# A change to a kernel

A Trainium2 kernel in Tile. Each change is traced through the code before it is run; then its result is given, and at the end why.

## The inputs

From the reference program:

~~~python
kernel_name = 'mk_seq_postln_d1_jaxref_r4_92fd38'
_drawn_inputs = setup_inputs
def setup_inputs(seed: int=0):
    np.random.seed(seed)
    _w = jnp.asarray
    def _L0_attn_setup():
        import jax, jax.numpy as jnp
        import numpy as np
        EMBED_DIM = 256
        PROJ_DIM = 64
        key = jax.random.key(seed)
        kx, kq, kk = jax.random.split(key, 3)
        x = jax.random.normal(kx, (8, 1024, EMBED_DIM), dtype=jnp.float32)
        scale = 1.0 / PROJ_DIM ** 0.5
        q_proj = jax.random.normal(kq, (EMBED_DIM, PROJ_DIM), dtype=jnp.float32) * scale
        k_proj = jax.random.normal(kk, (EMBED_DIM, PROJ_DIM), dtype=jnp.float32) * scale
        return {'x': x, 'q_proj': q_proj, 'k_proj': k_proj}
    _L0_attn_in = _L0_attn_setup()
    def _L0_ffn_setup():
        import jax, jax.numpy as jnp
        import numpy as np
        B, S, D, H, E, F, K = (2, 256, 256, 16, 8, 1024, 2)
        EPS = 1e-05
        def _layernorm(x, g, b):
            mu = jnp.mean(x, axis=-1, keepdims=True)
            var = jnp.mean(jnp.square(x - mu), axis=-1, keepdims=True)
            return (x - mu) * jax.lax.rsqrt(var + EPS) * g + b
        key = jax.random.key(seed)
        ks = jax.random.split(key, 12)
        w = lambda k, shape: jax.random.normal(k, shape, dtype=jnp.float32) * 0.02
        return {'x': jax.random.normal(ks[0], (B, S, D), dtype=jnp.float32), 'ln1_g': jnp.ones((D,), jnp.float32), 'ln1_b': jnp.zeros((D,), jnp.float32), 'ln2_g': jnp.ones((D,), jnp.float32), 'ln2_b': jnp.zeros((D,), jnp.float32), 'Wq': w(ks[1], (D, D)), 'Wk': w(ks[2], (D, D)), 'Wv': w(ks[3], (D, D)), 'Wo': w(ks[4], (D, D)), 'Wg': w(ks[5], (D, E)), 'W1': w(ks[6], (E, D, F)), 'b1': jnp.zeros((E, F), jnp.float32), 'W2': w(ks[7], (E, F, D)), 'b2': jnp.zeros((E, D), jnp.float32)}
    _L0_ffn_in = _L0_ffn_setup()
    _d = {'L0_attn_x': _L0_attn_in['x'], 'L0_attn_q_proj': _L0_attn_in['q_proj'], 'L0_attn_k_proj': _L0_attn_in['k_proj'], 'L0_ffn_ln1_g': _L0_ffn_in['ln1_g'], 'L0_ffn_ln1_b': _L0_ffn_in['ln1_b'], 'L0_ffn_ln2_g': _L0_ffn_in['ln2_g'], 'L0_ffn_ln2_b': _L0_ffn_in['ln2_b'], 'L0_ffn_Wq': _L0_ffn_in['Wq'], 'L0_ffn_Wk': _L0_ffn_in['Wk'], 'L0_ffn_Wv': _L0_ffn_in['Wv'], 'L0_ffn_Wo': _L0_ffn_in['Wo'], 'L0_ffn_Wg': _L0_ffn_in['Wg'], 'L0_ffn_W1': _L0_ffn_in['W1'], 'L0_ffn_b1': _L0_ffn_in['b1'], 'L0_ffn_W2': _L0_ffn_in['W2'], 'L0_ffn_b2': _L0_ffn_in['b2']}
    _x0 = _d['L0_attn_x']
    _d['L0_attn_x'] = jax.random.normal(jax.random.fold_in(jax.random.key(seed), 1), (1, 4096, 256), dtype=_x0.dtype)
    del _x0
    return _d
def setup_inputs(seed=0):
    import zlib
    import numpy as np
    out = dict(_drawn_inputs(seed))
    spreads = {'L0_ffn_ln1_g': (1.0, 0.6),
     'L0_ffn_ln1_b': (0.0, 0.8),
     'L0_ffn_ln2_g': (1.0, 0.6),
     'L0_ffn_ln2_b': (0.0, 0.409),
     'L0_ffn_b1': (0.0, 0.618),
     'L0_ffn_b2': (0.0, 0.1)}
    factors = {'L0_ffn_Wq': 8.0, 'L0_ffn_Wk': 8.0}
    for name, (base, spread) in spreads.items():
        noise = np.random.default_rng([zlib.crc32(name.encode()), seed]).standard_normal(out[name].shape)
        drawn = base * np.exp(spread * noise) if base else spread * noise
        out[name] = jnp.asarray(drawn.astype(out[name].dtype))
    for name, factor in factors.items():
        out[name] = (out[name] * factor).astype(out[name].dtype)
    return out
~~~

## The kernel

This version passes the check below. Parts that the changes do not touch are left out, as marked.

~~~python
from collections import deque
from contextlib import ExitStack
import concourse.bass as bass
import concourse.tile as tile
from concourse import mybir
from concourse.bass import ds
from concourse.masks import make_identity
from concourse._compat import with_exitstack
F32 = mybir.dt.float32
F16 = mybir.dt.float16
I32 = mybir.dt.int32
U32 = mybir.dt.uint32
AF = mybir.ActivationFunctionType
ALU = mybir.AluOpType
AX = mybir.AxisListType
# ... lines 16 to 38 left out
):
    nc = tc.nc
    P = 128
    N, D = x.shape
    NT = N // P
    CH = 512
    NC = N // CH
    TPC = CH // P
    H, DH = 16, 16
    NP = H // 2
    NG = 4
    E = wg.shape[1]
    F = w1.shape[2]
    FT = F // P
    KD = D // P
    LR = q_proj.shape[1]
    EPS = 1e-5
    MS = 32768.0
    VW = DH + 1
    BLK = 256
# ... lines 59 to 65 stand in the diff
    qh_d = dram.tile([2, P, N], F16, name="qh_d")
    ql_d = dram.tile([2, P, N], F16, name="ql_d")
    kh_d = dram.tile([2, P, N], F16, name="kh_d")
    kl_d = dram.tile([2, P, N], F16, name="kl_d")
    x2_d = dram.tile([N, D], F32, name="x2_d")
    list_d = dram.tile([NLIST, 1], I32, name="list_d")
    y_d = dram.tile([2 * N, D], F32, name="y_d")
    w1s_d = dram.tile([E, 2, P, KD, F], F16, name="w1s_d")
    w2s_d = dram.tile([E, 2, P, FT, D], F16, name="w2s_d")
    sc_d = dram.tile([E, P, KD + FT], F32, name="sc_d")
    ident = cp.tile([P, P], F32, name="ident")
    make_identity(nc, ident)
    ident16 = cp.tile([P, P], F16, name="ident16")
    nc.vector.tensor_copy(ident16, ident)
# ... lines 80 to 95 left out
    lnp = cp.tile([P, 4, KD], F32, name="lnp")
    wo_sb = cp.tile([P, KD, D], F32, name="wo_sb")
    wg_sb = cp.tile([P, KD, E], F32, name="wg_sb")
    wts = cp.tile([P, NT, 2], F32, name="wts")
    mainst = ExitStack()
    mp = mainst.enter_context(tc.tile_pool(name="mp", bufs=1))
    xs = cp.tile([P, NT, D], F32, name="xs")
    ks = mp.tile([P, NP, N], F16, name="ks")
    vs = mp.tile([P, NT, H * VW + 16], F32, name="vs")
    qsz = [mp.tile([P, 4, CH], F16, name=f"qsz{i}") for i in range(4)]
# ... lines 106 to 108 left out
    czero = mp.tile([2, CH], F16, name="czero")
    nc.vector.memset(czero, 0.0)
    smp = mainst.enter_context(tc.tile_pool(name="smp", bufs=2))
    ps1st = ExitStack()
    def rstd(dst, var):
# ... lines 114 to 128 stand in the diff
    nc.vector.memset(ckst, 0.0)
    nc.vector.memset(ckst[0:2, :], 1.0)
    nc.vector.memset(ckst[0:1, :], MS)
    qkp = wp.tile([P, KD, 2 * LR], F32, name="qkp")
    wq_sb = wp.tile([P, KD, D], F32, name="wq_sb")
    wk_sb = wp.tile([P, KD, D], F32, name="wk_sb")
    wv_sb = wp.tile([P, KD, D], F32, name="wv_sb")
    for t, src in ((qkp[:, :, :LR], q_proj), (qkp[:, :, LR:], k_proj)):
        nc.sync.dma_start(t, src.rearrange("(c p) n -> p c n", p=P))
    for c in range(NC):
        nc.sync.dma_start(
            xs[:, c * TPC : (c + 1) * TPC, :],
            x[c * CH : (c + 1) * CH, :].rearrange("(j p) d -> p j d", p=P),
        )
    for t, src in ((wq_sb, wq), (wk_sb, wk), (wv_sb, wv), (wo_sb, wo), (wg_sb, wg)):
        nc.sync.dma_start(t, src.rearrange("(c p) n -> p c n", p=P))
    for hd in range(2):
        for p in range(NP):
            nc.sync.dma_start(
                ks[64 * hd + 48 : 64 * hd + 64, p, :].rearrange("r (c n) -> r c n", n=CH),
                ckst.unsqueeze(1).to_broadcast([16, N // CH, CH]),
            )
    for i, t in enumerate((ln1_g, ln1_b, ln2_g, ln2_b)):
        nc.sync.dma_start(lnp[:, i, :], t)
    qkT = wp.tile([P, N], F32, name="qkT")
    kv_sb = wp.tile([LR, D + 1], F32, name="kv_sb")
    nc.vector.memset(kv_sb[:, D : D + 1], 1.0)
# ... lines 156 to 163 stand in the diff
                for j in range(TPC):
                    nc.tensor.transpose(
                        pt[:, j * P : (j + 1) * P], xs[:, c * TPC + j, kt * P : (kt + 1) * P], ident
                    )
                if kt == 0:
                    nc.vector.tensor_copy(xT[:, kt, :], pt)
                else:
                    nc.scalar.copy(xT[:, kt, :], pt)
            pq = a1p.tile([P, CH], F32, name="pq")
            for kt in range(KD):
                nc.tensor.matmul(pq, qkp[:, kt, :], xT[:, kt, :], start=(kt == 0), stop=(kt == KD - 1))
            nc.scalar.activation(qkT[:, c * CH : (c + 1) * CH], pq, AF.Exp)
            pk = a1p.tile([P, TPC, LR], F32, name="pk", bufs=1)
            for j in range(TPC):
                t = c * TPC + j
                nc.tensor.transpose(pk[:, j, :], qkT[LR:, t * P : (t + 1) * P], ident[LR:, LR:])
            kpr = a1.tile([P, TPC, LR], F32, name="kpr")
            nc.vector.tensor_copy(kpr, pk)
            for j in range(TPC):
                nc.tensor.matmul(
                    pkv, kpr[:, j, :], xs[:, c * TPC + j, :],
# ... lines 185 to 213 stand in the diff
    a2pst = ExitStack()
    a2p = a2pst.enter_context(tc.tile_pool(name="a2p", bufs=1, space=PSUM))
    def load_q(G):
        qc, g = divmod(G, NG)
        dst = qsz[G % 4].rearrange("p (a b) n -> p a b n", b=2)
        for hd in range(2):
            for r0, src in ((0, qh_d), (16, ql_d), (32, qh_d)):
                nc.sync.dma_start(
                    dst[64 * hd + r0 : 64 * hd + r0 + 16, :, hd, :],
                    src[hd, 32 * g : 32 * g + 32, qc * CH : (qc + 1) * CH].rearrange(
# ... lines 224 to 226 left out
            nc.sync.dma_start(
                dst[64 * hd + 48 : 64 * hd + 50, :, hd, :],
                czero.unsqueeze(1).to_broadcast([2, 2, CH]),
            )
    mxs = {}
    def s1_tile(G, hq, kc):
        hl, qt = divmod(hq, TPC)
        if G not in mxs:
            mxs[G] = smp.tile([P, 16, 8], F32, name="mx")
        pr = 2 * (G % NG) + hl // 2
        s1 = ps1.tile([P, CH], F32, name="s1")
        nc.tensor.matmul(
            s1, qsz[G % 4][:, hl, qt * P : (qt + 1) * P], ks[:, pr, kc * CH : (kc + 1) * CH],
            start=True, stop=True,
        )
        nc.vector.tensor_reduce(mxs[G][:, hq, kc : kc + 1], s1, AX.X, ALU.max)
    fst = {}
    def front_a(c):
        xc = xs[:, c * TPC : (c + 1) * TPC, :]
        f = fst[c] = {
            "mv": a2.tile([P, 2, TPC, 2], F32, name="mv", bufs=3),
            "rs": a2.tile([P, 2, TPC], F32, name="rs", bufs=3),
            "nb": a2.tile([P, 2, TPC], F32, name="nb", bufs=3),
            "bs": a2.tile([P, 2, TPC, 6], F32, name="bs", bufs=3),
# ... lines 251 to 274 left out
    def norm(f, i, dst, src):
        rs, nb = f["rs"][:, i, :], f["nb"][:, i, :]
        nc.vector.scalar_tensor_tensor(nb, f["mv"][:, i, :, 0], -1.0, rs, ALU.mult, ALU.mult)
# ... lines 278 to 281 left out
    def front_b(c):
        xc = xs[:, c * TPC : (c + 1) * TPC, :]
# ... lines 284 to 292 left out
        f["xh"] = a2.tile([P, TPC, D], F32, name="xh")
        norm(f, 1, f["xh"], xc)
        yield
    def front_t(c):
        xh = fst.pop(c)["xh"]
        hT = a2.tile([P, KD, CH], F32, name="hT")
        hTs[c] = hT
        for kt in range(KD):
# ... lines 301 to 307 left out
    def back(c):
        hT = hTs.pop(c)
        for w, scale, hi_d, lo_d in ((wk_sb, kscale, kh_d, kl_d), (wq_sb, qscale, qh_d, ql_d)):
            for hd in range(2):
# ... lines 312 to 318 left out
                lo = stg.tile([P, CH], F16, name="lo")
# ... lines 320 to 337 left out
        for i in range(2):
            pv = a2p.tile([P, 2, D], F32, name="pp", bufs=3)
# ... lines 340 to 345 left out
            for j in range(2):
                nc.scalar.copy(
# ... lines 348 to 350 left out
            yield
    hTs = {}
    NS1 = NGRP * 32 * 4
    att = ExitStack()
# ... lines 355 to 361 stand in the diff
            nc.vector.tensor_reduce(
                mm.rearrange("p (q b) a -> p a b q", b=2),
                mx.rearrange("p (a b q) k -> p a b q k", a=2, b=2), AX.X, ALU.max,
            )
            pk = smp.tile([P, 2 * TPC, 2, 2], F16, name="pkm")
            res = smp.tile([P, 2 * TPC, 2], F32, name="resm")
            nc.vector.tensor_scalar(pk[:, :, 0, :], mm, -1.0 / MS, None, ALU.mult)
            nc.vector.scalar_tensor_tensor(res, pk[:, :, 0, :], MS, mm, ALU.mult, ALU.add)
            nc.vector.tensor_scalar(pk[:, :, 1, :], res, -1.0, None, ALU.mult)
            yield
            bank = misc()
            pm = bank.bitcast(F16)
# ... lines 374 to 377 left out
            st = smp.tile([8, CH], F16, name="mst")
            nc.scalar.copy(st, pm[:8, :CH])
            msc = dram.tile([8, CH], F16, name="msc", bufs=2)
            nc.sync.dma_start(msc, st)
            dst = qsz[G % 4].rearrange("p (a b) n -> p a b n", b=2)
            for hd in range(2):
                nc.sync.dma_start(
                    dst[64 * hd + 48 : 64 * hd + 50, :, hd, :],
# ... lines 386 to 391 stand in the diff
        chain = deque()
        def run_fill():
# ... lines 394 to 404 stand in the diff
                "B": front_b(i - 1) if 1 <= i <= NC else iter(()),
                "T": front_t(i - 2) if 2 <= i < NC + 2 else iter(()),
                "K": back(i - 2) if 2 <= i < NC + 2 else iter(()),
            }
            s1q = deque((hq, i - 3) for hq in range(16)) if i >= 3 else deque()
            for n, step in enumerate("TABKAKBAKKBKK"):
                next(gen[step], None)
                for _ in range(1 + (n in (0, 5, 9))):
                    if s1q:
# ... lines 414 to 426 stand in the diff
            run_fill()
        pha.close()
        pp = att.enter_context(tc.tile_pool(name="pp", bufs=10))
        cx = att.enter_context(tc.tile_pool(name="cx", bufs=2))
        pts = {}
        ctxs = {}
        def emit_s2(T, j):
            G, kt = divmod(T, 32)
            pr = 2 * (G % NG) + j // 2
            r0 = 64 * (j % 2)
            s2 = ps2.tile([P, CH], F32, name="s2")
            nc.tensor.matmul(
                s2, ks[r0 : r0 + 50, pr, kt * P : (kt + 1) * P], qsz[G % 4][r0 : r0 + 50, j, :],
                start=True, stop=True,
            )
            p = pp.tile([P, CH], F32, name="p")
            nc.scalar.activation(p, s2, AF.Exp)
            pts[T, j] = p
        def emit_av(T):
            if T < 0:
                return
            G, kt = divmod(T, 32)
            bank = banks[G % 2]
            for j in range(4):
                h = 4 * (G % NG) + j
                nc.tensor.matmul(
                    bank[32 * j : 32 * j + 32, :], vs[:, kt, h * VW : h * VW + 32], pts.pop((T, j)),
                    start=(kt == 0), stop=(kt == 31), tile_position=(0, 32 * j),
                )
# ... lines 456 to 464 stand in the diff
            if g == 0:
                ctxs[qc] = cx.tile([P, TPC, D], F32, name="ctxs")
            bank = misc()
            for qt in range(TPC):
                nc.tensor.transpose(bank[:, qt * P : (qt + 1) * P], avs[:, qt * P : (qt + 1) * P], ident)
            pt = bank.rearrange("p (a c) -> p a c", c=32)
            rc = cx.tile([P, 16], F32, name="rc")
            nc.vector.reciprocal(rc, pt[:, :, DH])
            dst = ctxs[qc][:, :, g * 64 : g * 64 + 64].rearrange("p q (h d) -> p q h d", d=DH)
            for qt in range(TPC):
                nc.vector.tensor_tensor(
# ... lines 476 to 551 stand in the diff
            pr = cx.tile([P, TPC, E], F32, name="pr")
            nc.scalar.activation(pr, lg, AF.Exp)
            yield
            nc.vector.tensor_reduce(s4, pr, AX.X, ALU.add)
            nc.vector.reciprocal(s4, s4)
            nc.vector.tensor_tensor(pr, pr, s4.unsqueeze(2).to_broadcast([P, TPC, E]), ALU.mult)
            m8 = cx.tile([P, TPC, 8], F32, name="m8")
            i8 = cx.tile([P, TPC, 8], U32, name="i8")
            for j in range(TPC):
                nc.vector.max_with_indices(m8[:, j, :], i8[:, j, :], pr[:, j, :])
            yield
            nc.vector.tensor_reduce(s4, m8[:, :, 0:2], AX.X, ALU.add)
            nc.vector.reciprocal(s4, s4)
            nc.vector.tensor_tensor(
                wts[:, qc * TPC : (qc + 1) * TPC, :], m8[:, :, 0:2],
                s4.unsqueeze(2).to_broadcast([P, TPC, 2]), ALU.mult,
# ... lines 568 to 576 left out
            bank = misc()
            Af = A.rearrange("p a e -> p (a e)")
            W = TPC * 2 * E
            nc.tensor.matmul(bank[:, :W], tri, Af, start=True, stop=True)
            nc.tensor.matmul(bank[:, W : 2 * W], ones, Af, start=True, stop=True)
            base = cx.tile([P, TPC * 2, E], F32, name="base")
            tot = bank[:, W : 2 * W].rearrange("p (a e) -> p a e", e=E)
            nc.vector.tensor_copy(base[:, 0, :], off)
            for a in range(1, TPC * 2):
                nc.vector.tensor_tensor(base[:, a, :], base[:, a - 1, :], tot[:, a - 1, :], ALU.add)
            nc.vector.tensor_tensor(off, base[:, TPC * 2 - 1, :], tot[:, TPC * 2 - 1, :], ALU.add)
            nc.vector.tensor_tensor(base, base, bank[:, :W].rearrange("p (a e) -> p a e", e=E), ALU.add)
            nc.vector.tensor_tensor(base, base, A, ALU.mult)
            sl = cx.tile([P, TPC * 2], F32, name="sl")
            nc.vector.tensor_reduce(sl, base, AX.X, ALU.add)
            sli = cx.tile([P, TPC * 2], I32, name="sli")
            nc.vector.tensor_copy(sli, sl)
            yield
# ... lines 595 to 604 stand in the diff
                sc = cx.tile([P, KD + FT], F32, name="sc", bufs=1)
                dn = cx.tile([P, KD + FT], F32, name="dn", bufs=1)
                for u in range(4):
# ... lines 608 to 614 stand in the diff
                    else:
                        f0 = 4 * (u - KD)
                        nc.sync.dma_start(
                            wf.rearrange("p (c d) -> p c d", d=D),
# ... lines 619 to 642 stand in the diff
                    for part, t in ((0, hi), (1, lo)):
                        if u < KD:
                            nc.sync.dma_start(w1s_d[e, part, :, u, :], t)
                        else:
                            nc.sync.dma_start(
                                w2s_d[e, part, :, f0 : f0 + 4, :], t.rearrange("p (c d) -> p c d", d=D)
                            )
                    yield
                nc.sync.dma_start(sc_d[e], sc)
                yield
        bg = split_gen()
        padt = cx.tile([P, NLIST // P], I32, name="padt", bufs=1)
        nc.vector.memset(padt, PAD_CODE)
        nc.sync.dma_start(list_d.rearrange("(p n) o -> p (n o)", p=P), padt)
        NSTEP = NGRP * 32
        for T in range(NSTEP + 2):
            cur[0] = T
            emit_av(T - 2)
            def s1():
                nonlocal s1i
                if s1i < NS1:
                    emit_s1(s1i)
                    s1i += 1
                    if s1i % 128 == 0:
                        mgens.append(m_gen(s1i // 128 - 1))
# ... lines 668 to 674 left out
                emit_s2(T, 2)
                emit_s2(T, 3)
            s1()
            run_fill()
            if T >= 32 and T % 2 == 0:
# ... lines 680 to 686 stand in the diff
    ps1st.close()
    mainst.close()
    NDB = NBLK - E
    eb = cp.tile([1, 2, NDB], I32, name="eb")
    with tc.tile_pool(name="pl", bufs=1) as pl:
        cnt = pl.tile([1, E], F32, name="cnt")
        nc.vector.scalar_tensor_tensor(cnt, iota8[0:1, :], -float(N), off[0:1, :], ALU.mult, ALU.add)
        ci = pl.tile([1, E], I32, name="ci")
        nc.vector.tensor_scalar(ci, cnt, float(BLK - 1), None, ALU.add)
        nc.vector.tensor_scalar(ci, ci, BLK.bit_length() - 1, None, ALU.logical_shift_right)
        nb = pl.tile([1, E], F32, name="nb")
        nc.vector.tensor_scalar(nb, ci, 1.0, 1.0, ALU.max, ALU.subtract)
        cum = pl.tile([1, E], F32, name="cum")
        nc.vector.tensor_copy(cum[:, 0:1], nb[:, 0:1])
        for e in range(1, E):
            nc.vector.tensor_tensor(cum[:, e : e + 1], cum[:, e - 1 : e], nb[:, e : e + 1], ALU.add)
        bi_i = pl.tile([1, NDB], I32, name="bi_i")
# ... lines 704 to 712 left out
        nc.vector.tensor_reduce(ef, le, AX.X, ALU.add)
        nc.vector.tensor_tensor(le, le, nb.unsqueeze(1).to_broadcast(sh), ALU.mult)
        ex = pl.tile([1, NDB], F32, name="ex")
        nc.vector.tensor_reduce(ex, le, AX.X, ALU.add)
        nc.vector.tensor_tensor(ex, bi, ex, ALU.subtract)
        nc.vector.tensor_scalar(ex, ex, 1.0, float(BLK), ALU.add, ALU.mult)
        dm = pl.tile([1, NDB], F32, name="dm")
        nc.vector.tensor_scalar(dm, ef, float(E) - 0.5, None, ALU.is_lt)
        nc.vector.tensor_tensor(ex, ex, dm, ALU.mult)
        row = pl.tile([1, NDB], F32, name="row")
        nc.vector.scalar_tensor_tensor(row, ef, float(N), ex, ALU.mult, ALU.add)
        nc.vector.tensor_copy(eb[:, 0, :], row)
        nc.vector.tensor_scalar(ef, ef, float(E - 1), None, ALU.min)
        nc.vector.tensor_copy(eb[:, 1, :], ef)
    with (
        tc.tile_pool(name="mo", bufs=2) as mo,
        tc.tile_pool(name="mop", bufs=2, space=PSUM) as mop,
# ... lines 730 to 737 stand in the diff
                i = b - E
# ... lines 739 to 752 stand in the diff
        def moe_gather(b):
            s = blk[b]
            gi = mo.tile([P, 2], I32, name="gi", bufs=3)
            nc.vector.tensor_scalar(gi, s["lt"], 1, None, ALU.logical_shift_right)
            nc.vector.tensor_scalar(gi, gi, N - 1, None, ALU.min)
            s["xg"] = mo.tile([P, 2, D], F32, name="xg", bufs=3)
            for j in range(2):
                nc.gpsimd.indirect_dma_start(
                    out=s["xg"][:, j, :], out_offset=None, in_=x2_d,
# ... lines 762 to 764 left out
            for i in range(2):
                nc.vector.tensor_tensor(s["gb"][:, i, :], lnp[:, 2 + i, :], s["sc"][:, :KD], ALU.mult)
        def moe_x(b):
            s = blk[b]
# ... lines 769 to 775 left out
            s["xh"] = mo.tile([P, KD, BLK], F16, name="xhi")
            s["xl"] = mo.tile([P, KD, BLK], F16, name="xlo")
            for kt in range(KD):
                for dst in (s["xh"], xf):
                    nc.scalar.activation(
                        dst[:, kt, :], pt[:, kt, :], AF.Identity,
                        bias=s["gb"][:, 1, kt : kt + 1], scale=s["gb"][:, 0, kt : kt + 1],
# ... lines 783 to 813 left out
        def moe_down(b):
            s = blk.pop(b)
            w = s["w2"].rearrange("p h (c d) -> p h c d", c=FT)
            py = mop.tile([P, 2, D], F32, name="py", bufs=2)
            for j in range(2):
                ops = [(hw, f, m) for f in range(FT) for hw, m in ((0, "hh"), (1, "hh"), (0, "hl"))]
                for n, (hw, f, m) in enumerate(ops):
# ... lines 821 to 824 left out
                    if n % 12 == 11:
                        yield
            yt = mo.tile([P, 2, D], F32, name="yt")
            nc.vector.tensor_tensor(yt, py, s["b2"].unsqueeze(1).to_broadcast([P, 2, D]), ALU.add)
            for j in range(2):
                nc.gpsimd.indirect_dma_start(
                    out=y_d, out_offset=bass.IndirectOffsetOnAxis(ap=s["lt"][:, j : j + 1], axis=0),
                    in_=yt[:, j, :], in_offset=None, bounds_check=2 * N - 1, oob_is_err=False,
                )
# ... lines 834 to 844 stand in the diff
            down = moe_down(b - 1) if b >= 1 else iter(())
            for n in range(5):
                next(up, None)
                if n == 1 and b + 1 < NBLK:
                    moe_x(b + 1)
# ... lines 850 to 878 stand in the diff
    a = {k: _np.asarray(v) for k, v in inputs.items()}
    def cols(v):
        return v.reshape(2, 128).T
    def heads(w):
# ... lines 883 to 903 left out
def kernel(**inputs):
# ... lines 905 to 910 left out
    for name, a in _layouts(inputs).items():
        arrays[f"in_{name}_dram"] = a
        args.append(
            nc.dram_tensor(f"in_{name}_dram", a.shape, _mybir.dt.from_np(a.dtype), kind="ExternalInput").ap()
        )
    args.append(nc.dram_tensor("out_0_dram", _OUT_SHAPE, F32, kind="ExternalOutput").ap())
# ... lines 917 to 920 left out
~~~

## The check

Each version is built for the chip and then run in the instruction-level simulator with its race detector on. The run must end, and the outputs must be finite and agree with the reference within bounds. A version can fail by a data race, a semaphore race, a deadlock, NaN or inf, wrong values, a read of memory that it has not written, or a refusal by the build. The simulator fills memory that was never written with NaN and refuses most reads of bytes that still belong to an earlier tile. Tile gives a tile its slot at its first write; tiles of one tag take their slots in the order in which the code first writes them, while other ready work may be reordered; a deadlock over slots is found when the kernel is built.

## Change 1, to the kernel above

~~~diff
--- before.py
+++ after.py
@@ -59,7 +59,7 @@
     NBLK = 2 * N // BLK + E - 1
     NLIST = E * N + BLK
     PAD_CODE = 4 * N - 1
-    LEAD = 7
+    LEAD = 8
     NGRP = NC * NG
     dram = ctx.enter_context(tc.tile_pool(name="dram", bufs=1, space=DRAM))
     cp = ctx.enter_context(tc.tile_pool(name="cp", bufs=1))
@@ -114,15 +114,12 @@
         n = var.shape[1]
         nc.vector.tensor_scalar(dst, var, EPS, None, ALU.add)
         nc.gpsimd.tensor_tensor(dst, dst, mhalf[:, :n], ALU.pow)
-    def half_exponent(pool, v, up, down):
-        n = v.shape[1]
-        ei = pool.tile([P, n], I32, name="ei", bufs=1)
-        nc.vector.tensor_scalar(ei, v.bitcast(I32), 23, None, ALU.logical_shift_right)
-        nc.vector.tensor_scalar(ei, ei, 127, None, ALU.add)
-        nc.vector.tensor_scalar(ei, ei, 1, None, ALU.logical_shift_right)
-        nc.vector.tensor_scalar(up.bitcast(I32), ei, 23, None, ALU.logical_shift_left)
-        nc.vector.tensor_scalar(ei, ei, -1, 254, ALU.mult, ALU.add)
-        nc.vector.tensor_scalar(down.bitcast(I32), ei, 23, None, ALU.logical_shift_left)
+    def half_exponent(v, up, down):
+        nc.vector.tensor_scalar(
+            up.bitcast(I32), v.bitcast(I32), 1, 0x3F800000, ALU.logical_shift_right, ALU.bitwise_and
+        )
+        nc.vector.tensor_scalar(up.bitcast(I32), up.bitcast(I32), 64 << 23, None, ALU.add)
+        nc.vector.tensor_scalar(down.bitcast(I32), up.bitcast(I32), -1, 254 << 23, ALU.mult, ALU.add)
     pha = ExitStack()
     wp = pha.enter_context(tc.tile_pool(name="wp", bufs=1))
     ckst = wp.tile([16, CH], F16, name="ckst")
@@ -156,8 +153,34 @@
     qscale = wp.tile([P, 2], F32, name="qscale")
     kscale = wp.tile([P, 2], F32, name="kscale")
     with tc.tile_pool(name="a1", bufs=2) as a1, tc.tile_pool(name="a1p", bufs=2, space=PSUM) as a1p:
+        def balance():
+            bnd = a1.tile([P, KD], F32, name="bnd", bufs=1)
+            bnd2 = a1.tile([P, KD], F32, name="bnd2", bufs=1)
+            nc.vector.scalar_tensor_tensor(bnd, lnp[:, 0, :], -1.0, lnp[:, 0, :], ALU.mult, ALU.max)
+            nc.vector.scalar_tensor_tensor(bnd2, lnp[:, 1, :], -1.0, lnp[:, 1, :], ALU.mult, ALU.max)
+            nc.vector.scalar_tensor_tensor(bnd, bnd, 16.0, bnd2, ALU.mult, ALU.add)
+            pb = a1p.tile([P, 4], F32, name="pb", bufs=1)
+            for i, w in enumerate((wq_sb, wk_sb)):
+                aw = a1.tile([P, KD, D], F32, name="aw", bufs=1)
+                nc.vector.scalar_tensor_tensor(aw, w, -1.0, w, ALU.mult, ALU.max)
+                for hd in range(2):
+                    for kt in range(KD):
+                        nc.tensor.matmul(
+                            pb[:, 2 * i + hd : 2 * i + hd + 1],
+                            aw[:, kt, hd * P : (hd + 1) * P], bnd[:, kt : kt + 1],
+                            start=(kt == 0), stop=(kt == KD - 1),
+                        )
+            bb = a1.tile([P, 4], F32, name="bb", bufs=1)
+            nc.vector.tensor_scalar(bb, pb, 1e-18, 1e18, ALU.max, ALU.min)
+            ratio = a1.tile([P, 2], F32, name="ratio", bufs=1)
+            nc.vector.reciprocal(ratio, bb[:, 0:2])
+            nc.vector.tensor_tensor(ratio, ratio, bb[:, 2:4], ALU.mult)
+            half_exponent(ratio, qscale, kscale)
+            nc.vector.tensor_scalar(qscale, qscale, 0.25, None, ALU.mult)
         pkv = a1p.tile([LR, D], F32, name="pkv", bufs=1)
         for c in range(NC):
+            if c == NC - 2:
+                balance()
             xT = a1.tile([P, KD, CH], F32, name="xT")
             for kt in range(KD):
                 pt = a1p.tile([P, CH], F32, name="pt")
@@ -185,29 +208,6 @@
                     start=(c == 0 and j == 0), stop=(c == NC - 1 and j == TPC - 1),
                 )
         nc.vector.tensor_copy(kv_sb[:, :D], pkv)
-        bnd = a1.tile([P, KD], F32, name="bnd", bufs=1)
-        bnd2 = a1.tile([P, KD], F32, name="bnd2", bufs=1)
-        nc.vector.scalar_tensor_tensor(bnd, lnp[:, 0, :], -1.0, lnp[:, 0, :], ALU.mult, ALU.max)
-        nc.vector.scalar_tensor_tensor(bnd2, lnp[:, 1, :], -1.0, lnp[:, 1, :], ALU.mult, ALU.max)
-        nc.vector.scalar_tensor_tensor(bnd, bnd, 16.0, bnd2, ALU.mult, ALU.add)
-        pb = a1p.tile([P, 4], F32, name="pb", bufs=1)
-        for i, w in enumerate((wq_sb, wk_sb)):
-            aw = a1.tile([P, KD, D], F32, name="aw", bufs=1)
-            nc.vector.scalar_tensor_tensor(aw, w, -1.0, w, ALU.mult, ALU.max)
-            for hd in range(2):
-                for kt in range(KD):
-                    nc.tensor.matmul(
-                        pb[:, 2 * i + hd : 2 * i + hd + 1],
-                        aw[:, kt, hd * P : (hd + 1) * P], bnd[:, kt : kt + 1],
-                        start=(kt == 0), stop=(kt == KD - 1),
-                    )
-        bb = a1.tile([P, 4], F32, name="bb", bufs=1)
-        nc.vector.tensor_scalar(bb, pb, 1e-18, 1e18, ALU.max, ALU.min)
-        ratio = a1.tile([P, 2], F32, name="ratio", bufs=1)
-        nc.vector.reciprocal(ratio, bb[:, 0:2])
-        nc.vector.tensor_tensor(ratio, ratio, bb[:, 2:4], ALU.mult)
-        half_exponent(a1, ratio, qscale, kscale)
-        nc.vector.tensor_scalar(qscale, qscale, 0.25, None, ALU.mult)
     stg = pha.enter_context(tc.tile_pool(name="stg", bufs=2))
     a2 = pha.enter_context(tc.tile_pool(name="a2", bufs=2))
     ps1 = ps1st.enter_context(tc.tile_pool(name="ps1", bufs=3, space=PSUM))
@@ -355,7 +355,8 @@
     with tc.manual_schedule():
         def emit_s1(i):
             G, r = divmod(i, 128)
-            s1_tile(G, *divmod(r, 8))
+            kc, hq = divmod(r, 16)
+            s1_tile(G, hq, kc)
         def m_gen(G):
             mx = mxs.pop(G)
             mm = smp.tile([P, 2 * TPC, 2], F32, name="mm")
@@ -386,6 +387,8 @@
                     msc[4 * hd : 4 * hd + 4, :].rearrange("(r a) n -> r a n", r=2),
                 )
         cur = [0]
+        stores = []
+        pace = [3]
         def misc():
             return banks[((cur[0] - 2) // 32 + 1) % 2]
         mgens = []
@@ -394,11 +397,12 @@
             for g in list(mgens):
                 if next(g, 1):
                     mgens.remove(g)
-            while chain:
+            while chain and cur[0] % pace[0] == 0:
                 if next(chain[0], 1):
                     chain.popleft()
                     continue
                 break
+        s1i = 128
         for i in range(NC + 3):
             gen = {
                 "A": front_a(i) if i < NC else iter(()),
@@ -414,13 +418,16 @@
                         s1_tile(0, *s1q.popleft())
             while s1q:
                 s1_tile(0, *s1q.popleft())
+            if 5 <= i < NC + 2:
+                for _ in range(4):
+                    emit_s1(s1i)
+                    s1i += 1
         a2pst.close()
         psb = att.enter_context(tc.tile_pool(name="psb", bufs=1, space=PSUM))
         banks = [psb.tile([P, CH], F32, name=f"bank{i}") for i in range(2)]
         ps2 = att.enter_context(tc.tile_pool(name="ps2", bufs=3, space=PSUM))
-        s1i = 128
         mgens.append(m_gen(0))
-        for _ in range(LEAD):
+        while s1i < 128 + 4 * LEAD:
             for _ in range(4):
                 emit_s1(s1i)
                 s1i += 1
@@ -456,9 +463,7 @@
             if kt == 31:
                 avs = cx.tile([P, CH], F32, name="avs", bufs=1)
                 nc.scalar.copy(avs, bank)
-                chain.append(ctx_gen(G, avs))
-                if G % NG == NG - 1:
-                    chain.append(chunk_gen(G // NG))
+                mgens.append(ctx_gen(G, avs))
         def ctx_gen(G, avs):
             qc, g = divmod(G, NG)
             yield
@@ -476,76 +481,90 @@
                     dst[:, qt], pt[:, 4 * qt : 4 * qt + 4, :DH],
                     rc[:, 4 * qt : 4 * qt + 4].unsqueeze(2).to_broadcast([P, 4, DH]), ALU.mult,
                 )
+            if g == NG - 1:
+                chain.append(chunk_gen(qc))
+            yield
+        def half_gen(qc, half, ctxt, lg, misc, tags=("ctxT", "x2", "xh2", "mT")):
+            t0 = qc * TPC + 2 * half
+            bank = misc()
+            for j in range(2):
+                for kt in range(KD):
+                    nc.tensor.transpose(
+                        bank[:, (2 * kt + j) * P : (2 * kt + j + 1) * P],
+                        ctxt[:, 2 * half + j, kt * P : (kt + 1) * P], ident,
+                    )
+            ctxT = cx.tile([P, KD, 2 * P], F32, name="ctxT", tag=tags[0], bufs=1)
+            nc.scalar.copy(ctxT.rearrange("p k n -> p (k n)"), bank)
+            yield
+            bank = misc()
+            po = bank.rearrange("p (j d) -> p j d", j=2)
+            for j in range(2):
+                for kt in range(KD):
+                    nc.tensor.matmul(
+                        po[:, j, :], ctxT[:, kt, j * P : (j + 1) * P], wo_sb[:, kt, :],
+                        start=(kt == 0), stop=(kt == KD - 1),
+                    )
+            x2 = cx.tile([P, 2, D], F32, name="x2", tag=tags[1], bufs=1)
+            nc.vector.tensor_tensor(x2, po, xs[:, t0 : t0 + 2, :], ALU.add)
+            nc.gpsimd.tensor_tensor(xs[:, t0 : t0 + 2, :], xs[:, t0 : t0 + 2, :], x2, ALU.add)
+            yield
+            bs = cx.tile([P, 2, 6], F32, name="bs2")
+            mv = cx.tile([P, 2, 2], F32, name="mv2")
+            rs = cx.tile([P, 2], F32, name="rs2")
+            for j in range(2):
+                nc.vector.bn_stats(bs[:, j, :], x2[:, j, :])
+                nc.vector.bn_aggr(mv[:, j, :], bs[:, j, :])
+            rstd(rs, mv[:, :, 1])
+            yield
+            xh = cx.tile([P, 2, D], F32, name="xh2", tag=tags[2], bufs=1)
+            for j in range(2):
+                nc.vector.tensor_scalar(
+                    xh[:, j, :], x2[:, j, :], mv[:, j, 0:1], rs[:, j : j + 1], ALU.subtract, ALU.mult
+                )
+            nc.sync.dma_start(
+                x2_d[t0 * P : (t0 + 2) * P, :].rearrange("(j p) d -> p j d", p=P), xh
+            )
+            yield
+            bank = misc()
+            for j in range(2):
+                for kt in range(KD):
+                    nc.tensor.transpose(
+                        bank[:, (2 * kt + j) * P : (2 * kt + j + 1) * P],
+                        xh[:, j, kt * P : (kt + 1) * P], ident,
+                    )
+            mT = cx.tile([P, KD, 2 * P], F32, name="mT", tag=tags[3], bufs=1)
+            for kt in range(KD):
+                nc.scalar.activation(
+                    mT[:, kt, :], bank[:, 2 * kt * P : 2 * (kt + 1) * P], AF.Identity,
+                    bias=lnp[:, 3, kt : kt + 1], scale=lnp[:, 2, kt : kt + 1],
+                )
+            yield
+            bank = misc()
+            for j in range(2):
+                for kt in range(KD):
+                    nc.tensor.matmul(
+                        bank[:, j * E : (j + 1) * E], mT[:, kt, j * P : (j + 1) * P], wg_sb[:, kt, :],
+                        start=(kt == 0), stop=(kt == KD - 1),
+                    )
+            nc.vector.tensor_copy(
+                lg[:, 2 * half : 2 * half + 2, :], bank[:, : 2 * E].rearrange("p (j e) -> p j e", e=E)
+            )
             yield
         def chunk_gen(qc):
             ctxt = ctxs.pop(qc)
             lg = cx.tile([P, TPC, E], F32, name="lg")
-            for half in range(2):
-                t0 = qc * TPC + 2 * half
-                bank = misc()
-                for j in range(2):
-                    for kt in range(KD):
-                        nc.tensor.transpose(
-                            bank[:, (2 * kt + j) * P : (2 * kt + j + 1) * P],
-                            ctxt[:, 2 * half + j, kt * P : (kt + 1) * P], ident,
-                        )
-                ctxT = cx.tile([P, KD, 2 * P], F32, name="ctxT", bufs=1)
-                nc.scalar.copy(ctxT.rearrange("p k n -> p (k n)"), bank)
-                yield
-                bank = misc()
-                po = bank.rearrange("p (j d) -> p j d", j=2)
-                for j in range(2):
-                    for kt in range(KD):
-                        nc.tensor.matmul(
-                            po[:, j, :], ctxT[:, kt, j * P : (j + 1) * P], wo_sb[:, kt, :],
-                            start=(kt == 0), stop=(kt == KD - 1),
-                        )
-                x2 = cx.tile([P, 2, D], F32, name="x2", bufs=1)
-                nc.vector.tensor_tensor(x2, po, xs[:, t0 : t0 + 2, :], ALU.add)
-                nc.gpsimd.tensor_tensor(xs[:, t0 : t0 + 2, :], xs[:, t0 : t0 + 2, :], x2, ALU.add)
-                yield
-                bs = cx.tile([P, 2, 6], F32, name="bs2")
-                mv = cx.tile([P, 2, 2], F32, name="mv2")
-                rs = cx.tile([P, 2], F32, name="rs2")
-                for j in range(2):
-                    nc.vector.bn_stats(bs[:, j, :], x2[:, j, :])
-                    nc.vector.bn_aggr(mv[:, j, :], bs[:, j, :])
-                rstd(rs, mv[:, :, 1])
-                yield
-                xh = cx.tile([P, 2, D], F32, name="xh2", bufs=1)
-                for j in range(2):
-                    nc.vector.tensor_scalar(
-                        xh[:, j, :], x2[:, j, :], mv[:, j, 0:1], rs[:, j : j + 1], ALU.subtract, ALU.mult
-                    )
-                nc.sync.dma_start(
-                    x2_d[t0 * P : (t0 + 2) * P, :].rearrange("(j p) d -> p j d", p=P), xh
-                )
-                yield
-                bank = misc()
-                for j in range(2):
-                    for kt in range(KD):
-                        nc.tensor.transpose(
-                            bank[:, (2 * kt + j) * P : (2 * kt + j + 1) * P],
-                            xh[:, j, kt * P : (kt + 1) * P], ident,
-                        )
-                mT = cx.tile([P, KD, 2 * P], F32, name="mT", bufs=1)
-                for kt in range(KD):
-                    nc.scalar.activation(
-                        mT[:, kt, :], bank[:, 2 * kt * P : 2 * (kt + 1) * P], AF.Identity,
-                        bias=lnp[:, 3, kt : kt + 1], scale=lnp[:, 2, kt : kt + 1],
-                    )
-                yield
-                bank = misc()
-                for j in range(2):
-                    for kt in range(KD):
-                        nc.tensor.matmul(
-                            bank[:, j * E : (j + 1) * E], mT[:, kt, j * P : (j + 1) * P], wg_sb[:, kt, :],
-                            start=(kt == 0), stop=(kt == KD - 1),
-                        )
-                nc.vector.tensor_copy(
-                    lg[:, 2 * half : 2 * half + 2, :], bank[:, : 2 * E].rearrange("p (j e) -> p j e", e=E)
-                )
-                yield
+            if qc < NC - 1:
+                yield from half_gen(qc, 0, ctxt, lg, misc)
+                yield from half_gen(qc, 1, ctxt, lg, misc)
+            else:
+                other = ("whi", "wlo", "wf", "avs")
+                pair = [
+                    half_gen(qc, 0, ctxt, lg, lambda: banks[0]),
+                    half_gen(qc, 1, ctxt, lg, lambda: banks[1], other),
+                ]
+                while pair:
+                    pair = [g for g in pair if not next(g, 1)]
+                    yield
             s4 = cx.tile([P, TPC], F32, name="s4")
             nc.vector.tensor_reduce(s4, lg, AX.X, ALU.max)
             nc.vector.tensor_tensor(lg, lg, s4.unsqueeze(2).to_broadcast([P, TPC, E]), ALU.subtract)
@@ -595,10 +614,13 @@
             for j in range(TPC):
                 for k in range(2):
                     a = 2 * j + k
-                    nc.gpsimd.indirect_dma_start(
+                    ins = nc.gpsimd.indirect_dma_start(
                         out=list_d, out_offset=bass.IndirectOffsetOnAxis(ap=sli[:, a : a + 1], axis=0),
                         in_=code[:, qc * TPC + j, k : k + 1], in_offset=None,
                     )
+                    for other in stores:
+                        tc.declare_no_dep(ins.ins, other, reason="distinct slots")
+                    stores.append(ins.ins)
                 yield
         def split_gen():
             for e in range(E):
@@ -608,7 +630,7 @@
                     wf = cx.tile([P, F], F32, name="wf", bufs=1)
                     hi = cx.tile([P, F], F16, name="whi", bufs=1)
                     lo = cx.tile([P, F], F16, name="wlo", bufs=1)
-                    mx2 = cx.tile([P, 4], F32, name="mx2", bufs=1)
+                    sm = cx.tile([P, 4], F32, name="sm", bufs=1)
                     if u < KD:
                         nc.sync.dma_start(wf, w1[e, u * P : (u + 1) * P, :])
                         c0, nsc = u, 1
@@ -619,24 +641,20 @@
                             w2[e, f0 * P : (f0 + 4) * P, :].rearrange("(c p) d -> p c d", p=P),
                         )
                         c0, nsc = KD + f0, 4
+                    W = F // nsc
                     yield
-                    wq4 = wf.rearrange("p (c d) -> p c d", d=D)
-                    for i in range(2):
-                        nc.vector.tensor_reduce(
-                            mx2[:, 2 * i : 2 * i + 2], wq4[:, 2 * i : 2 * i + 2, :], AX.X, ALU.max,
-                            apply_absolute_value=True,
-                        )
+                    yield
+                    for i in range(nsc):
+                        cs = slice(i * W, (i + 1) * W)
+                        nc.scalar.activation(lo[:, cs], wf[:, cs], AF.Abs, accum_out=sm[:, i : i + 1])
                         yield
-                    if nsc == 1:
-                        nc.vector.tensor_reduce(mx2[:, 0:1], mx2, AX.X, ALU.max)
-                    mv = mx2[:, :nsc]
-                    nc.vector.tensor_scalar(mv, mv, 1e-30, None, ALU.max)
-                    half_exponent(cx, mv, sc[:, c0 : c0 + nsc], dn[:, c0 : c0 + nsc])
+                    half_exponent(sm[:, :nsc], sc[:, c0 : c0 + nsc], dn[:, c0 : c0 + nsc])
                     yield
                     for i in range(4):
                         k = c0 + (i if nsc == 4 else 0)
                         cs = slice(i * D, (i + 1) * D)
                         nc.scalar.activation(hi[:, cs], wf[:, cs], AF.Copy, scale=dn[:, k : k + 1])
+                        yield
                         nc.scalar.activation(wf[:, cs], wf[:, cs], AF.Copy, scale=dn[:, k : k + 1])
                         nc.gpsimd.tensor_tensor(lo[:, cs], wf[:, cs], hi[:, cs], ALU.subtract)
                         yield
@@ -680,7 +698,8 @@
                 next(bg, None)
             if T % 32 == 8 and T // 32 + 2 < NGRP:
                 load_q(T // 32 + 2)
-        while chain:
+        pace[0] = 1
+        while mgens or chain:
             cur[0] += 1
             run_fill()
     att.close()
@@ -730,8 +749,8 @@
         tc.manual_schedule(),
     ):
         blk = {}
-        def moe_weights(b):
-            s = blk[b] = {}
+        def moe_rows(b):
+            s = blk.setdefault(b, {})
             if b < E:
                 s["rows"], es = slice(b * N, b * N + BLK), slice(b, b + 1)
             else:
@@ -739,14 +758,24 @@
                 rrow = nc.sync.value_load(eb[0:1, 0, i : i + 1], min_val=0, max_val=E * N)
                 re = nc.sync.value_load(eb[0:1, 1, i : i + 1], min_val=0, max_val=E - 1)
                 s["rows"], es = ds(rrow, BLK), ds(re, 1)
+            s["es"] = es
             s["lt"] = mo.tile([P, 2], I32, name="lt", bufs=5)
-            nc.sync.dma_start(s["lt"], list_d[s["rows"], :].rearrange("(p j) o -> p (j o)", j=2))
+            ld = nc.sync.dma_start(s["lt"], list_d[s["rows"], :].rearrange("(p j) o -> p (j o)", j=2))
+            for ins in stores:
+                tc.add_manual_dep(
+                    ld.ins, ins.name,
+                    mybir.DependencyInfo(mybir.DependencyClass.Sync, mybir.DependencyReason.DATA),
+                    reason="the whole list",
+                )
             s["sc"] = mo.tile([P, KD + FT], F32, name="sct", bufs=4)
             nc.sync.dma_start(s["sc"], sc_d[es].rearrange("o p f -> p (o f)"))
             s["b1"] = mo.tile([P, FT], F32, name="b1t", bufs=4)
             nc.sync.dma_start(s["b1"], b1[es].rearrange("o p f -> p (o f)"))
             s["b2"] = mo.tile([P, D], F32, name="b2t", bufs=4)
             nc.sync.dma_start(s["b2"], b2[es, :].to_broadcast([P, D]))
+        def moe_weights(b):
+            s = blk.setdefault(b, {})
+            es = slice(b, b + 1) if b < E else s["es"]
             for n, src in (("w1", w1s_d), ("w2", w2s_d)):
                 s[n] = mo.tile([P, 2, 2048], F16, name=n + "t", bufs=3)
                 nc.sync.dma_start(s[n], src[es].rearrange("o h p c f -> p (o h) (c f)"))
@@ -834,11 +863,14 @@
             yield
         moe_weights(0)
         moe_weights(1)
+        moe_rows(0)
+        moe_rows(1)
         moe_gather(0)
         moe_gather(1)
         moe_x(0)
         for b in range(NBLK + 1):
             if b + 2 < NBLK:
+                moe_rows(b + 2)
                 moe_weights(b + 2)
                 moe_gather(b + 2)
             up = moe_up(b) if b < NBLK else iter(())
@@ -850,29 +882,34 @@
                 next(down, None)
     with tc.tile_pool(name="fin", bufs=3) as fin:
         for c in range(NC):
-            yy = fin.tile([P, TPC, 2, D], F32, name="yy")
+            yy = fin.tile([P, TPC, 2, D], F32, name="yy", bufs=4)
             nc.sync.dma_start(
                 yy, y_d[2 * c * CH : 2 * (c + 1) * CH, :].rearrange("(j p k) d -> p j k d", p=P, k=2)
             )
             bs = fin.tile([P, TPC, 6], F32, name="bs3")
             mv = fin.tile([P, TPC, 2], F32, name="mv3")
             rs = fin.tile([P, TPC], F32, name="rs3")
+            nb = fin.tile([P, TPC], F32, name="nb3")
+            xc = xs[:, c * TPC : (c + 1) * TPC, :]
             for j in range(TPC):
                 t = c * TPC + j
-                xt = xs[:, t, :]
-                for k in range(2):
-                    nc.vector.scalar_tensor_tensor(
-                        xt, yy[:, j, k, :], wts[:, t, k : k + 1], xt, ALU.mult, ALU.add
-                    )
-                nc.vector.bn_stats(bs[:, j, :], xt)
+                nc.scalar.activation(yy[:, j, 0, :], yy[:, j, 0, :], AF.Copy, scale=wts[:, t, 0:1])
+            nc.gpsimd.tensor_tensor(xc, xc, yy[:, :, 0, :], ALU.add)
+            for j in range(TPC):
+                t = c * TPC + j
+                nc.vector.scalar_tensor_tensor(
+                    xc[:, j, :], yy[:, j, 1, :], wts[:, t, 1:2], xc[:, j, :], ALU.mult, ALU.add
+                )
+                nc.vector.bn_stats(bs[:, j, :], xc[:, j, :])
                 nc.vector.bn_aggr(mv[:, j, :], bs[:, j, :])
             rstd(rs, mv[:, :, 1])
+            nc.vector.scalar_tensor_tensor(nb, mv[:, :, 0], -1.0, rs, ALU.mult, ALU.mult)
             o = fin.tile([P, TPC, D], F32, name="o")
             for j in range(TPC):
-                nc.vector.tensor_scalar(
-                    o[:, j, :], xs[:, c * TPC + j, :], mv[:, j, 0:1], rs[:, j : j + 1], ALU.subtract, ALU.mult
-                )
-            nc.scalar.dma_start(out[c * CH : (c + 1) * CH, :].rearrange("(j p) d -> p j d", p=P), o)
+                nc.scalar.activation(
+                    o[:, j, :], xc[:, j, :], AF.Identity, bias=nb[:, j : j + 1], scale=rs[:, j : j + 1]
+                )
+            nc.sync.dma_start(out[c * CH : (c + 1) * CH, :].rearrange("(j p) d -> p j d", p=P), o)
 _OUT_SHAPE = (4096, 256)
 def _layouts(inputs):
     import numpy as _np
~~~

### Trace

1. Hunks in order.
   - `LEAD` goes 7 to 8.
   - `half_exponent` becomes three int32 VectorE operations and drops tag `ei`.
   - `balance()` takes the scale computation and runs at `c == NC - 2` (tiles `bnd`, `bnd2`, `aw`, `pb`, `bb`, `ratio`). The old copy is removed.
   - `emit_s1` swaps the hq/kc order. `stores` and `pace` are added, and `chain` is paced.
   - `s1i` starts earlier and 4 score tiles are emitted per trip for i = 5 to 9.
   - `ctx_gen` moves from `chain` to `mgens` and appends `chunk_gen` itself.
   - `half_gen` is split out. The last chunk runs two halves on `banks[0]` and `banks[1]`, with tags whi, wlo, wf, avs for the second.
   - The list scatters get `declare_no_dep`.
   - `split_gen` replaces the max by a ScalarE Abs with `accum_out`, and has more yields.
   - The tail drains `mgens` too.
   - `moe_rows` is split from `moe_weights` and gains manual dependencies.
   - The final stage moves work to ScalarE and GpSimd; `yy` gets 4 slots and `out` is stored from sync.

2. `half_exponent`: is the bit arithmetic right? For exponent field e, `v >> 1 & 0x3F800000` leaves (e>>1)<<23, and adding `64 << 23` gives field (e>>1)+64. For e = 127 that is 127, so 1.0; the old (e+127)>>1 is 127 as well. The add and the `-1, 254 << 23` pair run in fp32. The Trainium skill says integers are exact only below 2^24 there, but every operand here is a small multiple of 2^23, so fp32 holds it exactly. The shift and the AND are both raw-bit operations. The product up*down has field sum 254, so it is 1 exactly. This closes.

3. `balance()` at c = 6. Who writes its inputs? `lnp`, `wq_sb` and `wk_sb` are loaded by earlier DMAs, and Tile orders the reads. In PSUM, pt 2, pq 2, pk 1, pkv 1 and pb 1 make 7 banks, as before the move. Does `start` in `pb` damage the open `pkv` group? `pkv` is another tile, hence another bank, while a first matmul clears only its own bank's bits. The four `pb` column groups run one after another and none is resumed. `aw` has one slot; its second write waits for the first four matmuls. This closes.

4. Early score tiles. At i = 5, `emit_s1(128)` gives G = 1, r = 0, kc = 0, hq = 0. Five trips emit 20 tiles, so s1i reaches 148 with kc at most 1. At trip i the group-0 queue uses kc = i - 3, already 2 at i = 5, so the key chunks 0 and 1 precede. `qsz[1]` needs `load_q(1)`, whose call is in left-out lines; the printed calls in the T loop begin at group 2. It uses only query chunk 0, which `back(0)` stores at i = 2. The deciding line is not printed. The `mx` tag has 2 slots and only groups 0 and 1 are live. All 128 pairs (hq, kc) are still covered by `divmod(r, 16)`.

5. The lead afterwards. `while s1i < 160` adds 12 tiles. At four per T, group 1 ends at T = 23 and `m_gen(1)` then has 8 more trips before `emit_s2` needs T = 32. Group G starts at T = 32(G-2)+24, after `load_q(G)` at 32(G-2)+8. The `mx` slot of G-2 was read when `m_gen(G-2)` ran, 33 trips earlier (for G = 2, in the lead loop before T = 0). This closes.

6. `ctx_gen` in `mgens`: can it share a bank with a chunk step or with `emit_av`? `avs` is copied at T with (T-2)%32 = 31. The first `next` in that T only yields. In T+1, `misc()` picks the bank other than the one of the new group, that is G's old bank. Every step that takes a bank also drains it before its yield, so another generator's step cannot land in between. `avs` has one slot and its next write is 32 trips later. Group 3 of a chunk appends `chunk_gen(qc)` after writing `ctxs`. This closes.

7. Pacing: a chunk has 12 half steps plus roughly 10 more, at one in three trips about 70 trips, below the 128 between chunks. `ctxs` with two slots suffices. In the tail `pace[0] = 1` and `cur` goes on from 1025. At 1026 `misc()` gives (1024//32+1)%2 = 1, the old bank of group 31, as wanted.

8. Last chunk's borrowed tags: does anything still use them? `split_gen` has per expert 2 × 13 + 2 × 16 + 1 = 59 yields, 472 in all. Even T from 32 to 1024 give 497 calls, so it ends near T = 974, before the last chunk begins after 1025. Sizes: `ctxT` 2048 B into whi 2048 B, `x2` 2048 B into wlo 2048 B, `xh2` 2048 B into wf 4096 B, `mT` 2048 B into avs 2048 B. `avs` of group 31 was read by `ctx_gen(31)` before. `bs2`, `mv2`, `rs2` have two slots for two interleaved halves. The halves use distinct banks, distinct xs rows and distinct `lg` rows. The name `other` is rebound later, but the tuple was already passed. This closes.

9. `split_gen` numerics. `accum_out` sums |w|: about 1024 × 0.016 = 16, so up is 4; for w2, 256 × 0.016 = 4, so up is 2. The scaled w1 is near 0.004, still normal in fp16; the low part near 2e-6 is subnormal with step 6e-8, a relative error near 1e-5. The activations grow by 4 and stay well inside fp16. Zero sums do not occur with random weights. `sm` is F32 and is written for every column read. `lo` serves as a dump and is rewritten by GpSimd before its store. All operands are in SBUF. This closes.

10. Scatters to `list_d` without mutual order. Slots are prefix counts plus expert offsets, so the 64 writes name distinct rows. The pad write must still precede: the first scatter waits for it on the GpSimd sequencer, and the skill says waits are made by the issuing sequencer before dispatch, so later scatters on that queue are issued after it. Reads: each `ld` takes a Sync dependency on all 64 `stores`, which replaces the transitive order that was removed. How the builder assigns semaphores to these is not printed. `sli` slots return only after their scatters.

11. Expert stage. `moe_weights(0)` and `(1)` run before rows but use `slice(b, b + 1)`, since b < E. In the loop `moe_rows(b+2)` sets `s["es"]` first. `setdefault` keeps one dictionary. Slots are unchanged, and `w1s_d`, `w2s_d` reads are tracked.

12. Final stage. `yy[:, j, 0, :]` is scaled by `wts[:, t, 0:1]`, GpSimd adds it in SBUF, and VectorE adds the second product. The ScalarE Identity gives x·rs - mean·rs, the same value. `yy` takes 4 × 8192 = 32768 B after the main pools close. No operand of GpSimd is in PSUM. This closes.

13. Forecast: no printed line leads to a failure. The riskiest new access is the read of `list_d` after unordered scatters, closed by `tc.add_manual_dep( ld.ins, ins.name, ...)` over all `stores`. Next is `qsz[1]` at i = 5, which rests on an unprinted call. A pass is the likeliest outcome, with a data race on the list the main alternative.

Verdict before the run: it passes the check (chance of passing: 79 in 100).

### Result

The version passed the check.

## Why change 1 passed

A near version deadlocked:

~~~text
DeadlockException: Deadlock detected!
Tile avs_8690 (needed by I-8691, InstTensorCopy from kernel.py::464) is waiting for a slot of tag 'avs' (without tag= or offset=, a tile's tag is its name) of pool 'cx' (bufs=1); all of that tag's slots are held by avs_7528.
Tile s2_8713 (needed by I-8714, InstMatmult from kernel.py::444) is waiting for a slot of tag 's2' (without tag= or offset=, a tile's tag is its name) of pool 'ps2' (bufs=3); all of that tag's slots are held by s2_8695, s2_8699, s2_8709.
If the tiles on a line above must be live at the same time, raise bufs= for their tag or give some of them another tag.
  line 932, in kernel: with _tile.TileContext(nc) as tc:
~~~

From that version to this one (the hunks that bear on the fault; 9 others are left out):

~~~diff
--- before.py
+++ after.py
@@ -463,7 +464,5 @@
                 avs = cx.tile([P, CH], F32, name="avs", bufs=1)
                 nc.scalar.copy(avs, bank)
-                chain.append(ctx_gen(G, avs))
-                if G % NG == NG - 1:
-                    chain.append(chunk_gen(G // NG))
+                mgens.append(ctx_gen(G, avs))
         def ctx_gen(G, avs):
             qc, g = divmod(G, NG)
@@ -483,4 +482,6 @@
                     rc[:, 4 * qt : 4 * qt + 4].unsqueeze(2).to_broadcast([P, 4, DH]), ALU.mult,
                 )
+            if g == NG - 1:
+                chain.append(chunk_gen(qc))
             yield
         def half_gen(qc, half, ctxt, lg, misc, tags=("ctxT", "x2", "xh2", "mT")):
@@ -696,5 +700,5 @@
                 load_q(T // 32 + 2)
         pace[0] = 1
-        while chain:
+        while mgens or chain:
             cur[0] += 1
             run_fill()
~~~

The likeliest place to break was the single slot of `avs`: `avs = cx.tile([P, CH], F32, name="avs", bufs=1)`. A group's copy needs the slot that the transposes in the previous group's `ctx_gen` still have to read.

In the near version those transposes sat in `chain`, which is served one step at a time, in order, and only when `cur[0] % pace[0] == 0`. With `chunk_gen` queued ahead of it, the next group's `ctx_gen` waits until that chunk, queued 32 trips earlier, is done. The chunk is 12 half steps, the softmax, top-2 and slot steps and the scatter steps, at least 19 in the printed code. By this version's step count and pace of one per three trips, a chunk queued with group 3 at T = 129 starts at T = 135, and the transposes of `ctx_gen(4)` come at T = 195 or later. The `avs` copy of group 5 is emitted at T = 193, so it is issued before the old tile's last reader.

The message fits: `avs_8690` waits on `avs_7528`, and `s2_8713` finds its three slots held, likely because the Exp reads that free them stand behind the blocked copy on ScalarE.

Here `mgens.append(ctx_gen(G, avs))` gives the reader a step on every trip, so it finishes one or two trips after the copy. `chunk_gen(qc)` enters `chain` only from inside `ctx_gen`. The deciding rule, that a slot is held until its tile's last use has finished, fits the message and Tile's slot rule.

The trace in hindsight. Step 6 decided it: `ctx_gen` off the paced queue, and the next `avs` write 32 trips later. Step 7 gave the chunk length but compared it only with the 128 trips between chunks, not with the 32 between `avs` writes.

Unproved, step 6: "Every step that takes a bank also drains it before its yield". The routing step takes `bank = misc()`, and its `base` lines read it before the yield, but `m_gen` does `pm = bank.bitcast(F16)` with lines left out; the claim is unproved for those rather than shown wrong.

Steps 4 (`load_q(1)`) and 10 (semaphores of the scatters) rested on unprinted code or builder behaviour. The pass settles both for the simulator; unordered scatters on the chip are not run.

To carry over. When generators are put on a slower, in-order queue, compare the worst wait of each tile's last reader with the interval at which its single-slot tag is written again, counting everything queued ahead of that reader.
